# A change to a kernel

A Trainium2 kernel in raw Bass. Each change is traced through the code before it is run; then its result is given, and at the end why.

## The inputs

The reference program's inputs, by name, type and shape:

~~~text
L0_attn_x: float32 [8, 512, 128]
L0_attn_P_q: float32 [16, 128, 64]
L0_attn_P_k: float32 [16, 128, 64]
L0_attn_P_v: float32 [16, 128, 64]
L0_attn_P_o: float32 [16, 128, 64]
L0_ffn_Wqkv: float32 [6, 128, 3072]
L0_ffn_q_scale: float32 [6, 64]
L0_ffn_k_scale: float32 [6, 64]
L0_ffn_Wo: float32 [6, 1024, 128]
L0_ffn_ln_g: float32 [6, 128]
L0_ffn_ln_b: float32 [6, 128]
L0_ffn_W1: float32 [6, 128, 682]
L0_ffn_b1: float32 [6, 682]
L0_ffn_W2: float32 [6, 341, 128]
L0_ffn_b2: float32 [6, 128]
~~~

## The kernel

This version passes the check below. Parts that the changes do not touch are left out, as marked.

~~~python
from contextlib import ExitStack
import numpy as np
import concourse.bass as bass
from concourse import mybir
F32 = mybir.dt.float32
F32R = mybir.dt.float32r
BF16 = mybir.dt.bfloat16
ALU = mybir.AluOpType
ACT = mybir.ActivationFunctionType
AX = mybir.AxisListType
NB = 8
T = 512
D = 128
P = 128
MT = T // P
H = 16
DH = 64
DEPTH = 6
WIN = 32
G = 4
HG = H // G
CQ = HG * DH
WP = T // (2 * WIN)
KW = 3 * WIN
# ... lines 25 to 28 left out
STEPS = H
NEG = -1e30
LN_EPS = 1e-5
def ge(engine, sem, count):
    if isinstance(count, int) and count <= 0:
        return
    engine.wait_ge(sem, count)
# ... lines 36 to 42 left out
        self.par, self.gpar = self.pos % 2, self.g % 2
def at(b, j, lag):
    c = j - lag
    if isinstance(b, int) and not 0 <= b * STEPS + c < NB * STEPS:
        return None
    return At(b, c)
# ... lines 49 to 61 left out
def first_attention(nc, dram, X, ident, banks):
    with ExitStack() as ctx:
        sb = lambda name, shape, dt=F32: ctx.enter_context(nc.sbuf_tensor("f_" + name, shape, dt))
        sem = lambda name: ctx.enter_context(nc.semaphore("f_" + name))
# ... lines 66 to 73 left out
        E = sb("E", [P, 2, MT, T])
        diag_only = sb("diag_only", [P, MT, P])
        ident_b, mask_b, mask_f = sb("ident_b", [P, P], BF16), sb("mask_b", [P, P], BF16), sb("mask_f", [P, P])
        negmax, esum = sb("negmax", [P, 2, MT]), sb("esum", [P, 4, MT])
        ediag, erec = sb("ediag", [P, 2, MT]), sb("erec", [P, 2, MT])
        prob, prob_all = sb("prob", [P, MT, H]), sb("prob_all", [P, MT, H])
        V = sb("V", [P, MT, H * DH])
        O = sb("O", [P, 2, T])
        OT = sb("OT", [P, 2, MT, P])
# ... lines 83 to 85 left out
        p_y, p_s, p_v, p_t, p_z = banks[0], banks[1:5], banks[5], banks[6], banks[7]
# ... lines 87 to 91 left out
        v_ready, v_out, o_ready, ot_ready, ot_out, z_ready = (sem(n) for n in ("v_ready", "v_out", "o_ready", "ot_ready", "ot_out", "z_ready"))
        sum_ready, stats_ready, aggr_ready, var_ready, rstd_ready, x_out = (sem(n) for n in ("sum_ready", "stats_ready", "aggr_ready", "var_ready", "rstd_ready", "x_out"))
        half_set = sem("half_set")
        with nc.Block() as block:
            @block.sync
            def _(sp):
# ... lines 98 to 102 left out
                with sp.Fori(1, NB) as b:
                    sp.wait_ge(xt_ready, b)
                    sp.dma_start(x_cur[:, :], tokens(X, b)).then_inc(xc_ready, 16)
                sp.wait_ge(xt_ready, NB)
                sp.dma_start(x_cur[:, :], tokens(X, NB - 1)).then_inc(xc_ready, 16)
            @block.tensor
            def _(pe):
                pe.wait_ge(loaded, 96)
                for q in range(4):
                    for h in range(4 * q, 4 * q + 4):
                        ins = pe.matmul(p_s[q][:, h % 4 * P:(h % 4 + 1) * P], pq_sb[:, h * D:(h + 1) * D],
                                        pk_sb[:, h * D:(h + 1) * D], start=True, stop=True)
                    ins.then_inc(m_made, 1)
                def transpose_x(b):
                    ge(pe, xc_ready, b * 16)
                    x = X if isinstance(b, int) and b == 0 else x_cur
                    for i in range(MT):
                        ins = pe.transpose(p_t[:, i * P:(i + 1) * P], x[:, i * P:(i + 1) * P], ident[:, :])
                    ins.then_inc(xt_ready, 1)
# ... lines 122 to 124 left out
                def step(b, j, odd):
                    a = at(b, j, 0)
                    def next_x():
# ... lines 128 to 131 left out
                    def logits():
# ... lines 133 to 143 left out
                    def projected():
                        if a:
# ... lines 146 to 150 left out
                            pe.matmul(p_y[:, :], mh[:, a.pos, :], xl[:, odd, :], start=False, stop=True).then_inc(y_ready, 1)
                    def values():
                        if a and j >= 8:
                            i, half = divmod(j - 8, 2)
# ... lines 155 to 158 left out
                            pe.matmul(p_v[:, :], xh[:, odd, q], pvl[:, c], start=False, stop=True).then_inc(v_ready, 1)
                    def out_projection():
                        o = at(b, j, STEPS)
                        if o and 5 <= j < 13:
                            i, half = divmod(j - 5, 2)
# ... lines 164 to 166 left out
                            for c in range(4):
                                ins = pe.matmul(p_z[:, i * P:(i + 1) * P], OT[:, half, c, :], po_sb[:, 4 * half + c, :],
                                                start=(half + c == 0), stop=(half == 1 and c == 3))
                            ins.then_inc(z_ready, 1)
                    def transposes():
                        o = at(b, j, STEPS)
                        if o and 4 <= j < 12:
# ... lines 174 to 177 left out
                            for c in range(4):
                                ins = pe.transpose(p_t[:, c * P:(c + 1) * P], O[:, j % 2, c * P:(c + 1) * P], ident[:, :])
                            ins.then_inc(ot_ready, 1)
# ... lines 181 to 184 left out
            def _(act):
                act.wait_ge(loaded, 96)
                for q in range(4):
                    act.wait_ge(m_made, q + 1)
                    act.activation(mh[:, 4 * q:4 * q + 4, :], p_s[q][:, :].rearrange("p (a b) -> p a b", a=4),
                                   ACT.Copy, scale=8.0).then_inc(w_hi, 1)
                act.activation(pvh[:, :], pv_sb[:, :], ACT.Copy).then_inc(w_hi, 1)
                def high_x(b, odd):
                    act.wait_ge(xt_ready, b + 1)
                    act.activation(xh[:, odd, :], p_t[:, :], ACT.Copy).then_inc(xh_ready, 1)
                high_x(0, 0)
                def step(b, j, odd):
# ... lines 197 to 199 left out
                    def high_y():
                        if a:
                            act.wait_ge(y_ready, a.k + 1)
                            ge(act, logits_ready, (a.k - 1) * MT)
                            act.activation(yh[:, a.par, :], p_y[:, :], ACT.Copy).then_inc(yh_ready, 1)
                    def exps():
# ... lines 206 to 215 left out
                    def values():
                        if a and j >= 8:
                            i, half = divmod(j - 8, 2)
                            act.wait_ge(v_ready, b * 8 + j - 7)
                            ge(act, o_ready, (b - 1) * 8 + j - 7)
                            act.activation(V[:, i, half * T:half * T + T], p_v[:, :], ACT.Copy).then_inc(v_out, 1)
                    def transposed():
                        o = at(b, j, STEPS)
                        if o and 4 <= j < 12:
                            act.wait_ge(ot_ready, o.batch * 8 + j - 3)
                            ge(act, z_ready, o.batch * 8 + j - 5)
                            act.activation(OT[:, j % 2, :, :], p_t[:, :].rearrange("p (c t) -> p c t", c=4),
                                           ACT.Copy).then_inc(ot_out, 1)
# ... lines 229 to 232 left out
            def _(pool):
                pool.memset(mhalf[:, :], -0.5).then_inc(half_set, 1)
                pool.wait_ge(half_set, 1)
                def step(b, j, odd):
                    o = at(b, j, STEPS)
                    if o and 3 <= j < 11:
                        i, half = divmod(j - 3, 2)
                        pool.wait_ge(v_out, o.batch * 8 + j - 2)
# ... lines 241 to 251 left out
            def _(dve):
                dve.wait_ge(loaded, 96)
                dve.tensor_copy(mask_b[:, :], mask_f[:, :]).then_inc(masks_made, 1)
                dve.tensor_copy(ident_b[:, :], ident[:, :]).then_inc(masks_made, 1)
# ... lines 256 to 262 left out
                def low_x(b, odd):
                    dve.wait_ge(xh_ready, b + 1)
                    dve.tensor_tensor(xl[:, odd, :], p_t[:, :], xh[:, odd, :].bitcast(F32), ALU.subtract).then_inc(xl_ready, 1)
                low_x(0, 0)
                def step(b, j, odd):
# ... lines 268 to 275 left out
                    def diagonals():
                        g = at(b, j, F_DIAGONAL)
                        if g:
                            for i in range(MT):
# ... lines 280 to 283 left out
                                dve.scalar_tensor_tensor(diag_only[:, i, :], E[:, g.par, i, i * P:(i + 1) * P], 1.0, ident[:, :], ALU.mult,
                                                         ALU.mult, accum_out=ediag[:, g.par, i:i + 1]).then_inc(diag_ready, 1)
                    def maxima():
                        s = at(b, j, F_LOGITS)
                        if s:
                            for i in range(MT):
# ... lines 290 to 292 left out
                                dve.tensor_reduce(negmax[:, s.par, i:i + 1], p_s[i][:, 0:(i + 1) * P], AX.X, ALU.max,
                                                  negate=True).then_inc(max_ready, 1)
                    def probs():
                        r = at(b, j, F_PROB)
                        if r:
                            dve.reciprocal(erec[:, r.par, :], esum[:, r.pos % 4, :]).then_inc(rec_ready, 1)
                            dve.wait_ge(rec_ready, r.k + 1)
                            dve.wait_ge(diag_ready, (r.k + 1) * MT)
                            dve.tensor_tensor(prob[:, :, r.pos], ediag[:, r.par, :], erec[:, r.par, :],
# ... lines 302 to 306 left out
                    def norms():
                        o = at(b, j, STEPS)
                        if o and j == 13:
                            dve.wait_ge(z_ready, (o.batch + 1) * 8)
                            ge(dve, x_out, o.batch)
                            dve.tensor_tensor(xn[:, :], tokens(X, o.batch), p_z[:, :], ALU.add).then_inc(sum_ready, 1)
                            dve.wait_ge(sum_ready, o.batch + 1)
                            statistics(dve, xn, st, ag, ve, stats_ready, aggr_ready, var_ready, o.batch)
                        if o and j == 14:
                            normalise(dve, xn, ag, rstd, rstd_ready, tokens(X, o.batch), x_out, o.batch)
                    for stage in (diagonals, low_y, maxima, norms, probs):
                        stage()
                every_step(dve, step, STEPS)
def statistics(dve, x, st, ag, ve, stats_ready, aggr_ready, var_ready, n):
    for i in range(MT):
        ins = dve.bn_stats(st[:, i, :], x[:, i * D:(i + 1) * D])
    ins.then_inc(stats_ready, 1)
    dve.wait_ge(stats_ready, n + 1)
    dve.memset(ve[:, :], 0.0)
    for i in range(MT):
        ins = dve.bn_aggr(ag[:, i, :], st[:, i, :])
    ins.then_inc(aggr_ready, 1)
    dve.wait_ge(aggr_ready, n + 1)
    dve.tensor_scalar(ve[:, :], ag[:, :, 1], LN_EPS, None, ALU.add).then_inc(var_ready, 1)
def normalise(dve, x, ag, rstd, rstd_ready, out, done, n):
    dve.wait_ge(rstd_ready, n + 1)
    for i in range(MT):
        ins = dve.tensor_scalar(out[:, i * D:(i + 1) * D], x[:, i * D:(i + 1) * D], ag[:, i, 0:1], rstd[:, i:i + 1],
                                ALU.subtract, ALU.mult)
    ins.then_inc(done, 1)
class Weights:
    def __init__(self, nc, ctx):
        sb = lambda name, shape: ctx.enter_context(nc.sbuf_tensor(name, shape, F32))
        self.qkv = sb("w_qkv", [P, G, 3 * CQ])
        self.scales = sb("w_scales", [P, 2, DH])
        self.out = sb("w_out", [P, 8, D])
        self.w1 = sb("w_w1", [P, 2 * DI])
        self.w2 = sb("w_w2", [P, NF, D])
        self.cols = sb("w_cols", [P, 2 + 2 * NF])
        self.b2 = sb("w_b2", [P, D])
    def attention_loads(self, dram, layer):
        return ((self.qkv[:, :, :], dram["qkv"][layer]),
                (self.scales[:, :, :], dram["scales"][layer].partition_broadcast(P)))
    def feed_forward_loads(self, dram, layer):
# ... lines 351 to 357 stand in the diff
        made[name] = ctx.enter_context(nc.sbuf_tensor("a_" + name, shape, dt))
    for n in ("wh", "wl"):
        sb(n, [P, G, 3 * CQ], F32R)
# ... lines 361 to 368 stand in the diff
    sb("xs", [P, T])
    for n in ("xh", "xl"):
        sb(n, [P, 2, XC], F32R)
    sb("sq", [P, 2 * CQ])
    for n in ("ssq", "ssqc", "rn"):
        sb(n, [P, 2, 2 * HG])
    for n in ("u", "v", "r"):
        sb(n, [P, 2, 2 * CQ])
    sb("QK", [P, 2, 4, XC])
    for n in ("V_even", "V_odd"):
        sb(n, [P, G, MT, CQ])
    sb("E", [P, 2, 4, KW])
    sb("PN", [P, 2, 4, KW])
    for n in ("negmax", "esum", "erec"):
        sb(n, [P, 2, 4])
    sb("PT", [KW, 2, 4, P])
    sb("OT", [P, 2, 2, T])
    return made
def attention_constants(nc, dram, ctx, A, ident):
    sem = lambda name: ctx.enter_context(nc.semaphore("c_" + name))
    loaded, zeroed, made = sem("loaded"), sem("zeroed"), sem("made")
    with nc.Block() as block:
        @block.sync
        def _(sp):
            for dst, src in ((A["tabs_c"][:, :, :, :], "rot_cos"), (A["tabs_s"][:, :, :, :], "rot_sin"),
                             (A["masks_f"][:, :, :], "windows")):
                sp.dma_start(dst, dram[src]).then_inc(loaded, 16)
        @block.gpsimd
        def _(pool):
            pool.memset(A["minus_half"][:, :], -0.5).then_inc(zeroed, 1)
            pool.memset(A["QK"][:, :, :, 0:WIN], 0.0).then_inc(zeroed, 1)
            pool.wait_ge(zeroed, 2)
        @block.vector
# ... lines 402 to 410 stand in the diff
        if act:
            act.activation(A["wh"][:, g, :], w.qkv[:, g, :], ACT.Copy).then_inc(S["aw_hi"], 1)
        if dve:
            dve.wait_ge(S["aw_hi"], g + 1)
            dve.tensor_tensor(A["wl"][:, g, :], w.qkv[:, g, :], A["wh"][:, g, :].bitcast(F32), ALU.subtract)
    if dve and groups[1] == G:
        rot_c, rot_s, tabs_c, tabs_s = A["rot_c"], A["rot_s"], A["tabs_c"], A["tabs_s"]
        dve.tensor_tensor(rot_c[:, :, :, :].rearrange("p m s f -> p m (s f)"),
                          tabs_c[:, :, :, :].rearrange("p m s f -> p m (s f)"),
                          w.scales[:, :, :].rearrange("p s f -> p (s f)").unsqueeze(1).to_broadcast([P, MT, 2 * DH]),
                          ALU.mult)
        swap = lambda x: x.rearrange("p s (h f) -> p s h f", h=2)
# ... lines 423 to 436 stand in the diff
            for dst, src in w.feed_forward_loads(dram, layer) + w.attention_loads(dram, layer):
                sp.dma_start(dst, src).then_inc(S["weights"], 16)
            moved = [0, 0]
            for b in range(NB):
                for j in range(STEPS):
                    a = at(b, j, 0)
                    if j == 0:
                        sp.wait_ge(S["xt"], b + 1)
                        sp.dma_start(x_cur[:, :], tokens(X, min(b + 1, NB - 1))).then_inc(S["xc"], 16)
                    done = S[f"v_moved{a.par}"]
                    sp.wait_ge(S["v_out"], a.k + 1)
                    ge(sp, done, moved[a.par])
                    sp.dma_start(V_odd[0:64, a.g, a.m, :], V_even[64:P, a.g, a.m, :]).then_inc(done, 16)
                    if a.m:
                        sp.dma_start(V_odd[64:KW, a.g, a.m - 1, :], V_even[0:WIN, a.g, a.m, :]).then_inc(done, 16)
                    moved[a.par] += 32 if a.m else 16
            for i in range(2):
                sp.wait_ge(S[f"v_moved{i}"], moved[i])
            sp.wait_ge(S["xc"], 16 * NB)
            sp.wait_ge(S["weights"], 96)
        @block.tensor
        def _(pe):
            def transpose_x(b):
# ... lines 460 to 477 stand in the diff
                        pe.matmul(p_qk[a.par][:, :], xh[:, odd, m], wh[:, g, 0:2 * CQ], start=True, stop=False)
                        pe.matmul(p_qk[a.par][:, :], xl[:, odd, m], wh[:, g, 0:2 * CQ], start=False, stop=False)
                        pe.matmul(p_qk[a.par][:, :], xh[:, odd, m], wl[:, g, 0:2 * CQ], start=False, stop=True).then_inc(S["qk"], 1)
# ... lines 481 to 493 stand in the diff
                        ins.then_inc(S["v"], 1)
                def outputs():
                    o = at(b, j, LAG_O)
                    if o:
                        pe.wait_ge(S["pt_out"], o.k + 1)
# ... lines 499 to 512 stand in the diff
                    if y:
                        pe.wait_ge(S["o_out"], y.k - y.m + 2 * (y.m // 2) + 2)
                        if y.pos == 0:
                            ge(pe, S["x_out"], y.batch)
                        i = y.m
                        for hp in range(2):
                            ins = pe.matmul(p_y[:, i * P:(i + 1) * P], OT[:, y.gpar, hp, i * P:(i + 1) * P],
                                            w.out[:, 2 * y.g + hp, :], start=(y.pos + hp == 0),
                                            stop=(y.g == G - 1 and hp == 1), skip_group_check=True)
                        ins.then_inc(S["y"], 1)
                def transpose_probs():
                    t = at(b, j, LAG_PT)
                    if t:
                        pe.wait_ge(S["pn"], t.k + 1)
                        ge(pe, S["pt_out"], t.k)
                        for n in range(4):
                            ins = pe.transpose(p_p[0:KW, n * P:(n + 1) * P], PN[:, t.par, n, :], ident[:, :])
                        ins.then_inc(S["pt"], 1)
                def transpose_qk():
                    t = at(b, j, LAG_T)
                    if t:
                        pe.wait_ge(S["r"], t.k + 1)
                        ge(pe, S["qk_out"], t.k)
                        for c in range(4):
                            ins = pe.transpose(p_t[:, c * P:(c + 1) * P], r[:, t.par, c * P:(c + 1) * P], ident[:, :])
                        ins.then_inc(S["qkt"], 1)
                def logits():
                    s = at(b, j, LAG_S)
                    if s:
# ... lines 542 to 557 stand in the diff
        @block.scalar
        def _(act):
# ... lines 560 to 567 stand in the diff
            def step(b, j, odd):
                a = at(b, j, 0)
                def next_x():
# ... lines 571 to 595 stand in the diff
                    o = at(b, j, LAG_O)
                    if o:
# ... lines 598 to 604 stand in the diff
                    if t:
                        act.wait_ge(S["pt"], t.k + 1)
                        ge(act, S["o"], t.k - 1)
                        act.activation(PT[:, t.par, :, :], p_p[0:KW, :].rearrange("p (n q) -> p n q", n=4),
                                       ACT.Copy).then_inc(S["pt_out"], 1)
                def queries_and_keys():
                    t = at(b, j, LAG_T)
                    if t:
                        act.wait_ge(S["qkt"], t.k + 1)
                        ge(act, S["logits"], t.k - t.m - 4)
# ... lines 615 to 628 stand in the diff
                        ge(pool, S["qkt"], a.k - 1)
                        heads = lambda x: x.rearrange("p (h f) -> p h f", f=DH)
                        pool.tensor_tensor(heads(r[:, a.par, :]), heads(u[:, a.par, :]),
                                           rn[:, a.par, :].unsqueeze(2).to_broadcast([P, 2 * HG, DH]),
                                           ALU.mult).then_inc(S["r"], 1)
                def power():
                    a = at(b, j, 0)
                    if a:
                        pool.wait_ge(S["red"], a.k + 1)
# ... lines 638 to 651 stand in the diff
        def _(dve):
            def split_x(b, odd):
                dve.wait_ge(S["xs"], b + 1)
                dve.tensor_copy(xh[:, odd, WIN:XC], xs[:, :]).then_inc(S["xh"], 1)
                dve.wait_ge(S["xh"], b + 1)
                dve.tensor_tensor(xl[:, odd, WIN:XC], xs[:, :], xh[:, odd, WIN:XC].bitcast(F32),
                                  ALU.subtract).then_inc(S["xl"], 1)
            dve.memset(xs[:, 0:1], 0.0).then_inc(S["x_pad"], 1)
            split_x(0, 0)
            def step(b, j, odd):
                a = at(b, j, 0)
                def next_x():
# ... lines 664 to 677 stand in the diff
                        view = lambda x: x.rearrange("p (s h f) -> p s h f", s=2, h=HG)
# ... lines 679 to 685 stand in the diff
                        tab = rot_s[:, c.m, :, :].rearrange("p s (t f) -> p s t f", t=2).unsqueeze(2).to_broadcast([P, 2, HG, 2, DH // 2])
# ... lines 687 to 693 stand in the diff
                        dve.tensor_tensor(u[:, c.par, :], u[:, c.par, :], v[:, c.par, :], ALU.add).then_inc(S["u"], 1)
                def norms():
                    if a:
                        dve.wait_ge(S["sq"], a.k + 1)
# ... lines 698 to 708 stand in the diff
                        dve.reciprocal(erec[:, s.par, :], esum[:, s.par, :]).then_inc(S["rec"], 1)
                def residual():
                    y = at(b, j, LAG_Y)
# ... lines 712 to 718 stand in the diff
                  "logits r qkt sq qk v max red u u_rot rec rn v_rot summed x_out").split()
def semaphores(nc, ctx, prefix, names):
    made = {n: ctx.enter_context(nc.semaphore(prefix + n)) for n in names}
    return made, list(made.values())
def clear(nc, sems):
    for s in sems:
        nc.sync.sem_clear(s)
    nc.all_engine_barrier()
def feed_forward(nc, dram, X, ident, banks, A, w, layer, S):
    with ExitStack() as ctx:
        sb = lambda name, shape, dt=F32: ctx.enter_context(nc.sbuf_tensor("d_" + name, shape, dt))
        w1h, w1l = sb("w1h", [P, 2 * DI], F32R), sb("w1l", [P, 2 * DI], F32R)
        minus_half = sb("minus_half", [P, MT])
        x_cur, y = A["x_cur"], A["sq"]
        xs, xn = A["v"][:, 0, :], A["r"][:, 0, :]
        st, ag = sb("st", [P, MT, 6]), sb("ag", [P, MT, 2])
        ve, rstd = sb("ve", [P, MT]), sb("rstd", [P, MT])
        xt, xh, xl = sb("xt", [P, T]), sb("xh", [P, T], F32R), sb("xl", [P, T], F32R)
        gate, h = sb("gate", [P, NF, T]), sb("h", [P, NF, T])
        p_x, p_n, p_h, p_y = banks[0], banks[1], banks[2:6], banks[7]
        p_r = banks[6]
        def every_batch(engine, step):
            for n in range(4):
                step(n)
            with engine.Fori(4, NB) as n:
                step(n)
            for n in range(NB, NB + 3):
                step(n)
        def run_stages(n, stages):
            for stage, lag in stages:
                if not isinstance(n, int) or 0 <= n - lag < NB:
                    stage(n - lag)
        with nc.Block() as block:
            @block.sync
            def _(sp):
                sp.dma_start(w.out[:, :, :], dram["wo"][layer]).then_inc(S["weights"], 16)
                with sp.Fori(1, NB) as b:
                    sp.wait_ge(S["xt"], b)
                    sp.dma_start(x_cur[:, :], tokens(X, b)).then_inc(S["xc"], 16)
                sp.wait_ge(S["weights"], 16)
            @block.tensor
            def _(pe):
                def transpose_x(b):
                    ge(pe, S["xc"], b * 16)
                    ge(pe, S["xs"], b)
                    x = X if isinstance(b, int) and b == 0 else x_cur
                    for i in range(MT):
                        ins = pe.transpose(p_x[:, i * P:(i + 1) * P], x[:, i * P:(i + 1) * P], ident[:, :])
                    ins.then_inc(S["xt"], 1)
                def back(b):
                    pe.wait_ge(S["xs"], b + 1)
                    ge(pe, S["normed"], b)
                    for i in range(MT):
                        ins = pe.transpose(p_n[:, i * P:(i + 1) * P], xs[:, i * P:(i + 1) * P], ident[:, :])
                    ins.then_inc(S["back"], 1)
                def again(b):
                    pe.wait_ge(S["normed"], b + 1)
                    ge(pe, S["affine"], b)
                    for i in range(MT):
                        ins = pe.transpose(p_r[:, i * P:(i + 1) * P], xn[:, i * P:(i + 1) * P], ident[:, :])
                    ins.then_inc(S["again"], 1)
                def up(b):
# ... lines 781 to 783 left out
                    for c, (o, n) in enumerate(FCH):
                        for part in range(2):
                            bank = p_h[2 * (c % 2) + part]
                            if c >= 2:
                                pe.wait_ge(S["h"] if part else S["gate"], NF * b + c - 1)
                            col = slice(DI * (1 - part) + o, DI * (1 - part) + o + n)
                            pe.matmul(bank[0:n, :], w1h[:, col], xh[:, :], start=True, stop=False)
                            pe.matmul(bank[0:n, :], w1l[:, col], xh[:, :], start=False, stop=False)
                            pe.matmul(bank[0:n, :], w1h[:, col], xl[:, :], start=False, stop=True).then_inc(S["up"], 1)
                def down(b):
                    ge(pe, S["x_out"], b)
                    for c, (o, n) in enumerate(FCH):
                        pe.wait_ge(S["h"], b * NF + c + 1)
                        for i in range(MT):
                            ins = pe.matmul(p_y[:, i * P:(i + 1) * P], h[0:n, c, i * P:(i + 1) * P], w.w2[0:n, c, :],
                                            start=(c + i == 0), stop=(c == NF - 1), skip_group_check=True)
                    ins.then_inc(S["down"], 1)
# ... lines 801 to 804 left out
            def _(act):
                def shift(b):
# ... lines 807 to 809 left out
                    act.activation(xs[64:P, 1:T], p_x[64:P, 0:T - 1], ACT.Copy).then_inc(S["xs"], 1)
# ... lines 811 to 824 left out
                act.activation(w1h[:, :], w.w1[:, :], ACT.Copy).then_inc(S["w_hi"], 1)
# ... lines 826 to 828 left out
            def _(pool):
                pool.memset(minus_half[:, :], -0.5).then_inc(S["const_made"], 1)
                pool.wait_ge(S["const_made"], 1)
                def power(b):
                    pool.wait_ge(S["var"], b + 1)
                    pool.tensor_tensor(rstd[:, :], ve[:, :], minus_half[:, :], ALU.pow).then_inc(S["rstd"], 1)
# ... lines 835 to 838 left out
            def _(dve):
                def products(b):
                    for c, (o, n) in enumerate(FCH):
# ... lines 842 to 844 left out
                        dve.scalar_tensor_tensor(h[0:n, c, :], p_h[2 * (c % 2) + 1][0:n, :],
                                                 w.cols[0:n, 3 + 2 * c:4 + 2 * c], gate[0:n, c, :], ALU.add,
# ... lines 847 to 857 left out
                def residual(b):
                    dve.wait_ge(S["down"], b + 1)
                    dve.tensor_tensor(y[:, :].rearrange("p (i d) -> p i d", d=D), p_y[:, :].rearrange("p (i d) -> p i d", d=D),
                                      w.b2[:, :].unsqueeze(1).to_broadcast([P, MT, D]), ALU.add).then_inc(S["x_out"], 1)
                    dve.wait_ge(S["x_out"], b + 1)
                    dve.tensor_tensor(tokens(X, b), tokens(X, b), y[:, :], ALU.add).then_inc(S["x_added"], 1)
# ... lines 864 to 866 left out
                def step(n):
                    run_stages(n, ((products, 3), (stats, 1), (split, 2), (residual, 3), (norm, 1)))
                    if isinstance(n, int) and n < 4:
                        split_attention_weights(A, w, S, (n, n + 1), dve=dve)
                dve.memset(xs[:, 0:1], 0.0).then_inc(S["pads"], 1)
# ... lines 872 to 874 left out
FEED_FORWARD_SEMS = ("aw_hi weights xc xt xs back normed again affine xl xh gate h up down w_hi w_lo pads const_made var rstd "
                     "stats aggr x_out x_added").split()
def last_norm(nc, X, X0, out):
    with ExitStack() as ctx:
        sb = lambda name, shape: ctx.enter_context(nc.sbuf_tensor("n_" + name, shape, F32))
        sem = lambda name: ctx.enter_context(nc.semaphore("n_" + name))
        y, x0 = sb("y", [P, NB, T]), sb("x0", [P, NB, T])
        x0_loaded, sum_ready = sem("x0_loaded"), sem("sum_ready")
        st, ag = sb("st", [P, NB, MT, 6]), sb("ag", [P, NB, MT, 2])
        ve, rstd, minus_half = sb("ve", [P, NB, MT]), sb("rstd", [P, NB, MT]), sb("minus_half", [P, MT])
        stats_ready, aggr_ready, var_ready, rstd_ready, y_ready, half_set, stored = (
            sem(n) for n in ("stats_ready", "aggr_ready", "var_ready", "rstd_ready", "y_ready", "half_set", "stored"))
        with nc.Block() as block:
            @block.vector
            def _(dve):
                for b in range(NB + 1):
                    if b < NB:
                        dve.wait_ge(x0_loaded, 16)
                        dve.tensor_tensor(X[:, b * T:(b + 1) * T], X[:, b * T:(b + 1) * T], x0[:, b, :],
                                          ALU.add).then_inc(sum_ready, 1)
                        dve.wait_ge(sum_ready, b + 1)
                        statistics(dve, X[:, b * T:(b + 1) * T], st[:, b], ag[:, b], ve[:, b], stats_ready, aggr_ready, var_ready, b)
                    if b:
                        normalise(dve, X[:, (b - 1) * T:b * T], ag[:, b - 1], rstd[:, b - 1], rstd_ready, y[:, b - 1, :], y_ready, b - 1)
            @block.gpsimd
            def _(pool):
                pool.memset(minus_half[:, :], -0.5).then_inc(half_set, 1)
                pool.wait_ge(half_set, 1)
                for b in range(NB):
                    pool.wait_ge(var_ready, b + 1)
                    pool.tensor_tensor(rstd[:, b, :], ve[:, b, :], minus_half[:, :], ALU.pow).then_inc(rstd_ready, 1)
            @block.sync
            def _(sp):
                sp.dma_start(x0[:, :, :], X0.rearrange("p (b t) -> p b t", b=NB)).then_inc(x0_loaded, 16)
                for b in range(NB):
                    sp.wait_ge(y_ready, b + 1)
                    sp.dma_start(out[:, b * MT:(b + 1) * MT, :], y[:, b, :].rearrange("p (n d) -> p n d", d=D)).then_inc(stored, 16)
                sp.wait_ge(stored, 16 * NB)
def build(nc, dram, out):
# ... lines 914 to 920 stand in the diff
            @block.sync
            def _(sp):
                sp.dma_start(ident[:, :], dram["ident"]).then_inc(ident_loaded, 16)
                sp.wait_ge(ident_loaded, 16)
        first_attention(nc, dram, X, ident, banks)
        with ExitStack() as inner:
            w = Weights(nc, inner)
            A = attention_buffers(nc, inner)
            attention_constants(nc, dram, inner, A, ident)
            SA, sa = semaphores(nc, inner, "a_", ATTENTION_SEMS)
            SF, sf = semaphores(nc, inner, "d_", FEED_FORWARD_SEMS)
            kept = inner.enter_context(nc.semaphore("kept"))
            with nc.Block() as block:
                @block.sync
                def _(sp):
                    for dst, src in w.attention_loads(dram, DEPTH - 1) + ((w.out[:, :, :], dram["wo"][DEPTH - 1]),):
                        sp.dma_start(dst, src).then_inc(SF["weights"], 16)
                    sp.dma_start(X0, X[:, :]).then_inc(kept, 16)
                    sp.wait_ge(kept, 16)
                @block.scalar
                def _(act):
                    act.wait_ge(SF["weights"], 48)
                    split_attention_weights(A, w, SF, (0, G), act=act)
                @block.vector
                def _(dve):
                    dve.wait_ge(SF["weights"], 48)
# ... lines 947 to 953 stand in the diff
        last_norm(nc, X, X0, out)
def tables():
    f = np.float32
    i, j = np.arange(P)[:, None], np.arange(P)[None]
    q, k = np.arange(P)[:, None] % 64, np.arange(KW)[None]
    seen = (q <= k) & (k <= q + WIN)
    windows = np.stack([np.concatenate([seen & (k >= WIN)] + [seen] * 3, 1), np.concatenate([seen] * 4, 1)], 1)
    half = np.arange(0, DH, 2, dtype=f)
    inv = f(1) / f(10000.0) ** (half / f(DH))
    t = np.arange(T, dtype=f)
    freqs = np.concatenate([t[:, None] * inv[None]] * 2, 1)
    base = (half + f(0.4 * DH)) / f(1.4 * DH)
    scale = base[None] ** ((t - f(T // 2)) / f(WIN // 2))[:, None]
    scale = np.concatenate([scale] * 2, 1)
    sign = np.where(np.arange(DH) < DH // 2, f(-1), f(1))
    both = lambda x: np.stack([x * scale * f(8.0), x * (f(1) / scale)], 1).reshape(MT, P, 2, DH).transpose(1, 0, 2, 3)
    return {"ident": np.eye(P, dtype=f), "causal": np.where(i >= j, 0, NEG).astype(f),
            "windows": np.where(windows, 0, NEG).astype(f), "rot_cos": both(np.cos(freqs)).astype(f),
            "rot_sin": both(np.sin(freqs) * sign).astype(f)}
def kernel(**inputs):
# ... lines 974 to 977 left out
    qkv = x[f + "Wqkv"].reshape(DEPTH, D, 3, G, CQ).transpose(0, 1, 3, 2, 4).reshape(DEPTH, D, G, 3 * CQ)
# ... lines 979 to 987 left out
    arrays = {
        "x": x["L0_attn_x"].reshape(NB * MT, P, D).transpose(1, 0, 2),
        "pqt": x["L0_attn_P_q"].transpose(2, 0, 1).reshape(DH, H * D),
        "pkt": x["L0_attn_P_k"].transpose(2, 0, 1).reshape(DH, H * D),
        "pv": x["L0_attn_P_v"].transpose(1, 0, 2).reshape(D, H * DH),
# ... lines 993 to 999 left out
    dram = {n[3:]: nc.dram_tensor(n, a.shape, F32, kind="ExternalInput").ap() for n, a in arrays.items()}
    out = nc.dram_tensor("out", (P, NB * MT, D), F32, kind="ExternalOutput").ap()
    build(nc, dram, out)
    r = run_bass_kernel_spmd(nc, [arrays], core_ids=[0])
    got = np.asarray(r.results[0]["out"])
    return np.ascontiguousarray(got.transpose(1, 0, 2)).reshape(NB, T, D)
~~~

## The check

Each version is built for the chip and then run in the instruction-level simulator with its race detector on. The run must end, and the outputs must be finite and agree with the reference within bounds. A version can fail by a data race, a semaphore race, a deadlock, NaN or inf, wrong values, a read of memory that it has not written, or a refusal by the build. The simulator fills memory that was never written with NaN and refuses most reads of bytes that still belong to an earlier tile.

## Change 1, to the kernel above

~~~diff
--- before.py
+++ after.py
@@ -351,7 +351,7 @@
         return ((self.w1[:, :], dram["w1"][layer]), (self.w2[:, :, :], dram["w2"][layer]),
                 (self.cols[:, :], dram["cols"][layer]), (self.b2[:, :], dram["b2"][layer].partition_broadcast(P)))
 XT_STEP = 5
-LAG_R, LAG_T, LAG_S, LAG_E, LAG_PT, LAG_O, LAG_Y = 1, 3, 5, 6, 8, 9, 11
+LAG_T, LAG_S, LAG_PT, LAG_O, LAG_Y = 2, 5, 6, 7, 8
 def attention_buffers(nc, ctx):
     made = {}
     def sb(name, shape, dt=F32):
@@ -361,8 +361,8 @@
     for n in ("tabs_c", "tabs_s", "rot_c", "rot_s"):
         sb(n, [P, MT, 2, DH])
     sb("masks_f", [P, 2, 4 * KW])
-    sb("masks", [P, 2, 4 * KW], F32R)
-    sb("ident_r", [P, P], F32R)
+    sb("masks", [P, 2, 2 * KW], BF16)
+    sb("ident_b", [P, P], BF16)
     sb("minus_half", [P, 2 * HG])
     sb("first_exp", [P, 1])
     sb("x_cur", [P, T])
@@ -402,9 +402,9 @@
         def _(dve):
             for n in ("xh", "xl"):
                 dve.memset(A[n][:, :, 0:WIN + 2].bitcast(F32), 0.0).then_inc(made, 1)
-            dve.tensor_copy(A["ident_r"][:, :], ident[:, :]).then_inc(made, 1)
+            dve.tensor_copy(A["ident_b"][:, :], ident[:, :]).then_inc(made, 1)
             dve.wait_ge(loaded, 48)
-            dve.tensor_copy(A["masks"][:, :, :], A["masks_f"][:, :, :]).then_inc(made, 1)
+            dve.tensor_copy(A["masks"][:, :, :], A["masks_f"][:, :, 0:2 * KW]).then_inc(made, 1)
             dve.wait_ge(made, 4)
 def split_attention_weights(A, w, S, groups, act=None, dve=None):
     for g in range(*groups):
@@ -423,14 +423,16 @@
         for m in range(MT):
             dve.tensor_tensor(swap(rot_s[:, m, :, :]), swap(tabs_s[:, m, :, :]), swap(w.scales[:, :, :])[:, :, ::-1, :],
                               ALU.mult)
-def windowed_attention(nc, X, ident, banks, A, w, dram, layer, S):
-    wh, wl, rot_c, rot_s, masks, ident_r, minus_half = (
-        A[n] for n in ("wh", "wl", "rot_c", "rot_s", "masks", "ident_r", "minus_half"))
+def windowed_attention(nc, X, ident, psum, banks, A, w, dram, layer, S):
+    wh, wl, rot_c, rot_s, masks, ident_b, minus_half = (
+        A[n] for n in ("wh", "wl", "rot_c", "rot_s", "masks", "ident_b", "minus_half"))
     x_cur, xs, xh, xl, sq, ssq, ssqc, rn, u, v, r = (
         A[n] for n in ("x_cur", "xs", "xh", "xl", "sq", "ssq", "ssqc", "rn", "u", "v", "r"))
     QK, V_even, V_odd, E, PN, negmax, esum, erec, PT, OT = (
         A[n] for n in ("QK", "V_even", "V_odd", "E", "PN", "negmax", "esum", "erec", "PT", "OT"))
-    p_qk, p_v, p_t, p_s, p_p, p_o, p_y = banks[0:2], banks[2], banks[3], banks[4], banks[5], banks[6], banks[7]
+    p_qk, p_vo, p_t, p_p, p_y = banks[0:2], banks[2], banks[5], banks[6], banks[7]
+    p_s = psum[:, 3:5, 0:2 * KW]
+    p_x = p_qk[1 - XT_STEP % 2]
     with nc.Block() as block:
         @block.sync
         def _(sp):
@@ -460,18 +462,21 @@
                 ge(pe, S["xc"], b * 16)
                 x = X if isinstance(b, int) and b == 0 else x_cur
                 for i in range(MT):
-                    ins = pe.transpose(p_v[:, i * P:(i + 1) * P], x[:, i * P:(i + 1) * P], ident[:, :])
+                    ins = pe.transpose(p_x[:, i * P:(i + 1) * P], x[:, i * P:(i + 1) * P], ident[:, :])
                 ins.then_inc(S["xt"], 1)
             def step(b, j, odd):
                 a = at(b, j, 0)
                 def next_x():
                     if a and j == XT_STEP:
-                        ge(pe, S["v_out"], a.k)
+                        ge(pe, S["sq"], a.k)
+                        ge(pe, S["v_rot"], a.k)
                         transpose_x(b + 1)
                 def project():
                     if a:
                         if j == 0:
                             pe.wait_ge(S["xl"], b + 1)
+                        if j == XT_STEP + 1:
+                            pe.wait_ge(S["xs"], b + 2)
                         ge(pe, S["sq"], a.k - 1)
                         ge(pe, S["v_rot"], a.k - 1)
                         m, g = slice(WIN + a.m * P, WIN + (a.m + 1) * P), a.g
@@ -481,13 +486,11 @@
                 def values():
                     if a:
                         g = a.g
-                        ge(pe, S["v_out"], a.k)
-                        if j in (0, XT_STEP):
-                            pe.wait_ge(S["xs"], b + 1 + (j > 0))
+                        ge(pe, S["o_out"], a.k - LAG_O + 1)
                         c = slice(2 * CQ, 3 * CQ)
                         for n in range(1 + (a.m == MT - 1)):
                             m = slice((a.m + n) * P, (a.m + n) * P + (WIN if n else P))
-                            to = p_v[0:WIN if n else P, n * CQ:(n + 1) * CQ]
+                            to = p_vo[0:WIN if n else P, n * CQ:(n + 1) * CQ]
                             pe.matmul(to, xh[:, odd, m], wh[:, g, c], start=True, stop=False)
                             pe.matmul(to, xl[:, odd, m], wh[:, g, c], start=False, stop=False)
                             ins = pe.matmul(to, xh[:, odd, m], wl[:, g, c], start=False, stop=True)
@@ -499,14 +502,15 @@
                         pe.wait_ge(S["v_out"], o.k - o.m + 4)
                         pe.wait_ge(S["v_moved0"], (o.group + 1) * 48)
                         pe.wait_ge(S["v_moved1"], (o.group + 1) * 64)
-                        ge(pe, S["o_out"], o.k)
+                        if a:
+                            pe.wait_ge(S["v_out"], a.k)
                         half, hp = divmod(o.m, 2)
                         for n in range(4):
                             V = (V_odd if n % 2 else V_even)[0:KW, o.g, 2 * half + n // 2, :]
                             for h in range(2):
-                                q, c = slice(64 * h, 64 * h + 64), hp * P + 64 * h
-                                ins = pe.matmul(p_o[q, n * 64:(n + 1) * 64], V[:, c:c + DH], PT[:, o.par, n, q],
-                                                start=True, stop=True)
+                                q, c, side = slice(64 * h, 64 * h + 64), hp * P + 64 * h, 64 * ((h + n) % 2)
+                                ins = pe.matmul(p_vo[q, n * 64:(n + 1) * 64], V[:, c:c + DH],
+                                                PT[:, o.par, n, side:side + 64], start=True, stop=True)
                         ins.then_inc(S["o"], 1)
                 def output_projection():
                     y = at(b, j, LAG_Y)
@@ -542,16 +546,22 @@
                         half, hp = divmod(s.m, 2)
                         pe.wait_ge(S["qk_out"], s.k - s.m + 2 * half + 2)
                         ge(pe, S["exp"], s.k)
-                        pe.matmul(p_s[:, 0:4 * KW], ident_r[:, :], masks[:, int(half > 0), :], start=True, stop=True)
+                        sides = (slice(0, 64), slice(64, P))
+                        for n in range(2):
+                            for h in range(2):
+                                q = sides[h]
+                                pe.matmul(p_s[sides[(h + n) % 2], n, :], ident_b[q, q], masks[q, int(half > 0 or n > 0), :],
+                                          start=True, stop=True)
                         for n in range(4):
                             first = 64 * (4 * half + n)
                             for h in range(2):
-                                q = slice(64 * h, 64 * h + 64)
-                                ins = pe.matmul(p_s[q, n * KW:(n + 1) * KW], QK[q, s.gpar, hp, WIN + first:WIN + first + 64],
+                                q = sides[h]
+                                ins = pe.matmul(p_s[sides[(h + n) % 2], n % 2, n // 2 * KW:(n // 2 + 1) * KW],
+                                                QK[q, s.gpar, hp, WIN + first:WIN + first + 64],
                                                 QK[q, s.gpar, 2 + hp, first:first + KW], start=False, stop=True,
                                                 skip_group_check=True)
                         ins.then_inc(S["logits"], 1)
-                for stage in (project, next_x, outputs, transpose_probs, transpose_qk, values, logits, output_projection):
+                for stage in (project, next_x, logits, outputs, transpose_probs, transpose_qk, values, output_projection):
                     stage()
             transpose_x(0)
             every_step(pe, step, LAG_Y + 1)
@@ -560,8 +570,8 @@
             def shift_x(b):
                 act.wait_ge(S["xt"], b + 1)
                 ge(act, S["xl"], b)
-                act.activation(xs[0:64, :], p_v[0:64, :], ACT.Copy)
-                act.activation(xs[64:P, 1:T], p_v[64:P, 0:T - 1], ACT.Copy).then_inc(S["xs"], 1)
+                act.activation(xs[0:64, :], p_x[0:64, :], ACT.Copy)
+                act.activation(xs[64:P, 1:T], p_x[64:P, 0:T - 1], ACT.Copy).then_inc(S["xs"], 1)
             act.activation(A["first_exp"][:, :], minus_half[:, 0:1], ACT.Exp)
             act.wait_ge(S["x_pad"], 1)
             shift_x(0)
@@ -571,25 +581,24 @@
                     if a and j == XT_STEP:
                         shift_x(b + 1)
                 def values():
-                    v_ = at(b, j, 1)
-                    if v_:
-                        act.wait_ge(S["v"], v_.k + 1)
-                        ge(act, S["o"], v_.k - v_.m - 12)
-                        if v_.m == MT - 1:
-                            act.activation(V_odd[64:KW, v_.g, v_.m, :], p_v[0:WIN, CQ:], ACT.Copy)
-                        act.activation(V_even[:, v_.g, v_.m, :], p_v[:, 0:CQ], ACT.Copy).then_inc(S["v_out"], 1)
+                    if a:
+                        act.wait_ge(S["v"], a.k + 1)
+                        ge(act, S["o"], a.k - a.m - 12)
+                        if a.m == MT - 1:
+                            act.activation(V_odd[64:KW, a.g, a.m, :], p_vo[0:WIN, CQ:], ACT.Copy)
+                        act.activation(V_even[:, a.g, a.m, :], p_vo[:, 0:CQ], ACT.Copy).then_inc(S["v_out"], 1)
                 def squares():
                     if a:
                         act.wait_ge(S["qk"], a.k + 1)
                         ge(act, S["summed"], a.k)
                         act.activation(sq[:, :], p_qk[a.par][:, :], ACT.Square).then_inc(S["sq"], 1)
                 def exps():
-                    s = at(b, j, LAG_E)
+                    s = at(b, j, LAG_S)
                     if s:
                         act.wait_ge(S["max"], s.k + 1)
                         ge(act, S["pn"], s.k - 1)
                         for n in range(4):
-                            ins = act.activation(E[:, s.par, n, :], p_s[:, n * KW:(n + 1) * KW], ACT.Exp,
+                            ins = act.activation(E[:, s.par, n, :], p_s[:, n % 2, n // 2 * KW:(n // 2 + 1) * KW], ACT.Exp,
                                                  bias=negmax[:, s.par, n:n + 1], accum_out=esum[:, s.par, n:n + 1])
                         ins.then_inc(S["exp"], 1)
                 def outputs():
@@ -598,7 +607,7 @@
                         act.wait_ge(S["o"], o.k + 1)
                         ge(act, S["y"], o.k - o.m - 4)
                         half, hp = divmod(o.m, 2)
-                        act.activation(OT[:, o.gpar, hp, 4 * 64 * half:4 * 64 * (half + 1)], p_o[:, 0:4 * 64],
+                        act.activation(OT[:, o.gpar, hp, 4 * 64 * half:4 * 64 * (half + 1)], p_vo[:, 0:4 * 64],
                                        ACT.Copy).then_inc(S["o_out"], 1)
                 def probs():
                     t = at(b, j, LAG_PT)
@@ -615,14 +624,14 @@
                         c = WIN + t.m * P
                         act.activation(QK[:, t.gpar, :, c:c + P], p_t[:, :].rearrange("p (h t) -> p h t", h=4),
                                        ACT.Copy).then_inc(S["qk_out"], 1)
-                for stage in (values, exps, next_x, squares, queries_and_keys, outputs, probs):
+                for stage in (squares, next_x, outputs, exps, probs, queries_and_keys, values):
                     stage()
             every_step(act, step, LAG_Y + 1)
         @block.gpsimd
         def _(pool):
             def step(b, j, odd):
                 def units():
-                    a = at(b, j, LAG_R)
+                    a = at(b, j, 0)
                     if a:
                         pool.wait_ge(S["u"], a.k + 1)
                         pool.wait_ge(S["rn"], a.k + 1)
@@ -638,14 +647,14 @@
                         ge(pool, S["r"], a.k - 1)
                         pool.tensor_tensor(rn[:, a.par, :], ssqc[:, a.par, :], minus_half[:, :], ALU.pow).then_inc(S["rn"], 1)
                 def probs():
-                    s = at(b, j, LAG_E)
+                    s = at(b, j, LAG_S)
                     if s:
                         pool.wait_ge(S["rec"], s.k + 1)
                         ge(pool, S["pt"], s.k - 1)
                         pool.tensor_tensor(PN[:, s.par, :, :], E[:, s.par, :, :],
                                            erec[:, s.par, :].unsqueeze(2).to_broadcast([P, 4, KW]),
                                            ALU.mult).then_inc(S["pn"], 1)
-                for stage in (units, power, probs):
+                for stage in (probs, power, units):
                     stage()
             every_step(pool, step, LAG_Y + 1)
         @block.vector
@@ -664,14 +673,14 @@
                     if a and j == XT_STEP + 1:
                         split_x(b + 1, 1 - odd)
                 def maxima():
-                    s = at(b, j, LAG_E)
+                    s = at(b, j, LAG_S)
                     if s:
                         dve.wait_ge(S["logits"], s.k + 1)
                         ge(dve, S["exp"], s.k - 1)
-                        dve.tensor_reduce(negmax[:, s.par, :], p_s[:, 0:4 * KW].rearrange("p (n k) -> p n k", n=4), AX.X,
+                        dve.tensor_reduce(negmax[:, s.par, :].rearrange("p (i b) -> p b i", b=2), p_s.rearrange("p b (i k) -> p b i k", i=2), AX.X,
                                           ALU.max, negate=True).then_inc(S["max"], 1)
                 def cosines():
-                    c = at(b, j, LAG_R)
+                    c = at(b, j, 0)
                     if c:
                         dve.wait_ge(S["sq"], c.k + 1)
                         ge(dve, S["r"], c.k - 1)
@@ -679,7 +688,7 @@
                         tab = rot_c[:, c.m, :, :].unsqueeze(2).to_broadcast([P, 2, HG, DH])
                         dve.tensor_tensor(view(u[:, c.par, :]), view(p_qk[c.par][:, :]), tab, ALU.mult).then_inc(S["u_rot"], 1)
                 def sines():
-                    c = at(b, j, LAG_R)
+                    c = at(b, j, 0)
                     if c:
                         ge(dve, S["u"], c.k - 1)
                         halves = lambda x: x.rearrange("p (s h t f) -> p s h t f", s=2, h=HG, t=2)
@@ -687,7 +696,7 @@
                         dve.tensor_tensor(halves(v[:, c.par, :]), halves(p_qk[c.par][:, :])[:, :, :, ::-1, :], tab,
                                           ALU.mult).then_inc(S["v_rot"], 1)
                 def add():
-                    c = at(b, j, LAG_R)
+                    c = at(b, j, 0)
                     if c:
                         dve.wait_ge(S["u_rot"], c.k + 1)
                         dve.wait_ge(S["v_rot"], c.k + 1)
@@ -698,11 +707,13 @@
                         ge(dve, S["red"], a.k - 1)
                         dve.tensor_reduce(ssq[:, a.par, :], sq[:, :].rearrange("p (h f) -> p h f", f=DH), AX.X,
                                           ALU.add).then_inc(S["summed"], 1)
+                def clamp():
+                    if a:
                         dve.wait_ge(S["summed"], a.k + 1)
                         ge(dve, S["rn"], a.k - 1)
                         dve.tensor_scalar(ssqc[:, a.par, :], ssq[:, a.par, :], 1e-24, None, ALU.max).then_inc(S["red"], 1)
                 def reciprocals():
-                    s = at(b, j, LAG_E)
+                    s = at(b, j, LAG_S)
                     if s:
                         dve.wait_ge(S["exp"], s.k + 1)
                         ge(dve, S["pn"], s.k - 1)
@@ -712,7 +723,7 @@
                     if y and y.pos == STEPS - 1:
                         dve.wait_ge(S["y"], y.k + 1)
                         dve.tensor_tensor(tokens(X, y.batch), tokens(X, y.batch), p_y[:, :], ALU.add).then_inc(S["x_out"], 1)
-                for stage in (maxima, cosines, sines, add, reciprocals, norms, next_x, residual):
+                for stage in (maxima, norms, cosines, clamp, sines, reciprocals, add, next_x, residual):
                     stage()
             every_step(dve, step, LAG_Y + 1)
 ATTENTION_SEMS = ("x_pad xs xc weights xt xh xl qk_out pt_out v_out v_moved0 v_moved1 o_out o y pn pt exp "
@@ -914,7 +925,8 @@
     with ExitStack() as ctx:
         X = ctx.enter_context(nc.sbuf_tensor("X", [P, NB * T], F32))
         ident = ctx.enter_context(nc.sbuf_tensor("ident", [P, P], F32))
-        banks = [ctx.enter_context(nc.psum_tensor(f"bank{i}", [P, 512], F32)) for i in range(8)]
+        psum = ctx.enter_context(nc.psum_tensor("bank", [P, 8, 512], F32))
+        banks = [psum[:, i, :] for i in range(8)]
         X0 = nc.dram_tensor("x0_kept", (P, NB * T), F32).ap()
         ident_loaded = ctx.enter_context(nc.semaphore("ident_loaded"))
         with nc.Block() as block:
@@ -947,7 +959,7 @@
                     split_attention_weights(A, w, SF, (0, G), dve=dve)
             clear(nc, sf)
             with nc.Fori(0, DEPTH) as layer:
-                windowed_attention(nc, X, ident, banks, A, w, dram, layer, SA)
+                windowed_attention(nc, X, ident, psum, banks, A, w, dram, layer, SA)
                 clear(nc, sa)
                 feed_forward(nc, dram, X, ident, banks, A, w, layer, SF)
                 clear(nc, sf)
~~~

### Trace

1. The hunks in order.
- Lags become T 2, S 5, PT 6, O 7, Y 8. R and E are dropped.
- `masks` shrinks to BF16 [P,2,192]. `ident_r` becomes `ident_b` BF16, and the constant copies follow.
- The banks are remapped: `p_vo` is bank 2 (values and attention outputs), `p_s` is banks 3 and 4, `p_t` is bank 5, `p_p` is bank 6, `p_y` is bank 7, and `p_x` is `p_qk[0]`.
- PE: `next_x` waits on `sq` and `v_rot`. `project` gains an `xs` wait at j=6. `values` waits on `o_out`. `outputs` gains a wait on `v_out` only `if a:` and drops its `o_out` wait. The logits use swapped sides. The stage order changes.
- ACT, Pool and DVE: new lags, orders and `p_s` indices. `clamp` is split off.
- `psum` becomes one [P,8,512] tensor and the banks become views of it.

2. Masks. Window n goes to bank slot `n % 2`, columns `n // 2 * KW`. Bank 3 holds windows 0 and 2, bank 4 holds 1 and 3. With half=0, n=0 takes index 0, which is [first, seen]. Everything else takes [seen, seen]. `windows` repeats every 64 rows, so the swapped output side does not alter the mask. The copy of columns 0:192 supplies both. `ident_b` and `masks` are written in `attention_constants`, before the first read, and `dve.wait_ge(made, 4)` still counts two memsets and two copies. This closes.

3. Row tiles. The Trainium skill on PSUM warns that two row tiles writing one bank × quadrant collide. In bank 3, h=0 (row tile 0) writes partitions 0–63 and h=1 writes 64–127. In bank 4 the pairing is reversed. Windows n and n+2 have the same parity, so each quadrant has one row tile throughout. The mask with `start=True` covers all 192 columns of both halves before QK accumulates with `start=False`. The values are right.

4. Reduction and outputs. `negmax` is viewed as "p (i b) -> p b i", so n = 2i+b, which matches bank b, slot i. The `exps` reads use the same rule. After the transpose, head h of window n sits in PT columns 64*((h+n)%2), which is `side`. Shapes are K=96, M=64, N=64. Operands are legal: PSUM reads by DVE and ACT, fp32 in PSUM.

5. `p_x` in `p_qk[0]`. At j=5, `project` writes `p_qk[1]`. Bank 0 was last used by j=4, and `ge(pe, S["sq"], a.k)` with `v_rot` at a.k covers its readers. Cosines precede sines on the in-order DVE. At j=6, `pe.wait_ge(S["xs"], b + 2)` holds the next write until `shift_x(b+1)` has read. For batch 0, `xl` ≥ 1 follows `xs`. The last batch still transposes b+1=8 with `xc` ≥ 128, which SP supplies. This closes.

6. Could the new order deadlock? Take middle step k.
- PE logits(k-5) need `exp` ≥ k-5 (ACT, step k-1) and at most `qk_out` k-3 (ACT item k-4, step k-2).
- PE outputs(k-7) need `pt_out` k-6 and `v_out` k, both from ACT step k-1.
- PE transposes need `pn` k-5 and `r` k-1 from Pool step k-1.
- PE values(k) need `o_out` k-6, from ACT outputs(k-7) in step k. That follows only squares(k) and the x shift, whose PE sources come earlier in the step.
- ACT exps(k-5) need DVE maxima, the first DVE stage. DVE reciprocals need those exps, and Pool probs need the reciprocals. Pool power and units follow, needing `red`, `u` and `rn`.

There is no cycle.

7. `p_vo`, steady state. At step k, outputs(k-7) wait for `v_out` ≥ k, so values(k-1) has been copied out. Values(k) wait for `o_out` ≥ k-6, so outputs(k-7) has been copied out. Both directions close while `a` exists.

8. `p_vo`, tail: outputs over outputs. `values` is gone, and so is its `o_out` wait. Step 130 writes outputs(123). The wait `pt_out` ≥ 124 comes from ACT probs(123) at step 129. ACT outputs(122) stands before it in the list `squares, next_x, outputs, exps, probs, ...`. ACT is strict FIFO, and `pt_out` counts its completion, so the old read is over. This closes, and the same holds for the other tail steps.

9. `p_vo`, tail: outputs over the last values. There are 128 items. Step 127 is the last with `a`, since `at` returns None at b=8, j=0, lag 0. PE values(127) write `p_vo[0:128, 0:256]` and, because m=3, `p_vo[0:32, 256:512]`. ACT reads both in its `values` stage and increments `v_out` to 128.

At step 128, o.k=121, m=1, group 30. PE's waits before writing `p_vo[q, n*64:(n+1)*64]` are:
- logits(123): `qk_out` ≥ 120+2+2=124 and `exp` ≥ 123;
- outputs(121): `pt_out` ≥ 122, `v_out` ≥ 121-1+4=124, `v_moved0` ≥ 31*48=1488, `v_moved1` ≥ 31*64=1984;
- `if a: pe.wait_ge(S["v_out"], a.k)` is skipped, because a is None.

The meaning of m and group is confirmed by the move totals. Even items move 16+32=48 per group and odd items 32+32=64.

10. Does any of those waits imply ACT values(127)? ACT step 127 runs squares(127), outputs(120), exps(122), probs(121), queries_and_keys(125), values(127).
- `exp` 123 is exps(122), before the values stage.
- `pt_out` 122 is probs(121), also before it.
- `qk_out` 124 is item 123, at ACT step 125.
- `v_out` 124 is item 123.
- The move counts belong to group 30, items up to 123.
- PE's last wait in step 127, output_projection(119), is `o_out` ≥ 120.

None of them reaches values(127). The next ACT increment after it, `o_out` for 121, itself depends on the write in question. So PE may overwrite columns 0:256 of bank 2 while ACT still reads them. Nothing orders the two, and the access is also same bank, same quadrants.

11. Was this hole present before? Formerly values used bank 2 and outputs bank 6, so the two never met. The sharing is new, and this boundary occurs at the end of attention in the first layer. In time, only output_projection(119) and logits(123) on PE separate the two while ACT makes two copies. A detector based on ordering has the pair regardless of timing.

12. Remaining places. E, PN, PT and OT keep waits by item number. QK overwrite waits `logits` ≥ t.k-t.m-4. `p_s` rewriting waits for `exp` ≥ s.k, and maxima precede exps through `max`. `clamp` waits for `summed`. PSUM is exactly 8 banks. No second fault appears.

13. Forecast: the values, shapes and steady state hold. The missing `v_out` ≥ 128 at step 128 leaves PE's write of `p_vo` unordered with ACT's read of the last values. A data race in the first layer's tail is the expected failure. The remaining doubt is whether the left-out `every_step` adds an order there.

Verdict before the run: it fails with a data race (chance of passing: 10 in 100).

### Result

The version failed with a data race.

~~~text
PsumBankConflict: PSUM bank conflict (core 0): Activation READ(bank) and the earlier PE WRITE(bank) both use PSUM bank 2, partitions 0-31, and nothing orders them: the earlier instruction is PE instruction #3204 and engine Activation is only synchronized with PE instructions through #3198.
Prior Instruction I-7716 :  PE Matmult out=[dt.float32@bank_set+1024:[[4096, 128], [1, 256]]] in=[dt.float32r@a_wl_set+512:[[3072, 128], [1, 256]], dt.float32r@a_xh_set+128:[[1088, 128], [1, 128]]] start_tensor_calc=False stop_tensor_calc=True tile_size=(128, 128) tile_position=(0, 0)  update:S[a_v]++1
Current Instruction I-11209 : ACT Activation wait:S[a_v]>=1 out=[dt.float32@a_V_even_set:[[4096, 128], [1, 256]]] in=[dt.float32@bank_set+1024:[[4096, 128], [1, 256]], 0, 1, 0] func=ActivationFunctionType.Copy  update:S[a_v_out]++1
~~~

## Trying a fix

The message names the head, not the tail of step 9. The PE write uses `a_wl_set+512` and `a_xh_set+128`: g=0, m=1, so values(1). The Activation copies bank 2 into `a_V_even_set` after `a_v` >= 1: values(0). Six matmuls separate #3198 from #3204: project(1) and values(1). The change replaced `ge(pe, S["v_out"], a.k)` in `values` by `ge(pe, S["o_out"], a.k - LAG_O + 1)`, whose count a.k-6 is not positive through item 6, so `ge` returns. The `v_out` wait in `outputs` starts only at step 7, against step 7's claim. Both waits are needed in `values`. The mirror slip, `if a:` in `outputs`, leaves step 128 without `v_out` >= 128; it needs the full count NB * STEPS.

~~~diff
--- before.py
+++ after.py
@@ -487,4 +487,5 @@
                     if a:
                         g = a.g
+                        ge(pe, S["v_out"], a.k)
                         ge(pe, S["o_out"], a.k - LAG_O + 1)
                         c = slice(2 * CQ, 3 * CQ)
@@ -503,6 +504,5 @@
                         pe.wait_ge(S["v_moved0"], (o.group + 1) * 48)
                         pe.wait_ge(S["v_moved1"], (o.group + 1) * 64)
-                        if a:
-                            pe.wait_ge(S["v_out"], a.k)
+                        pe.wait_ge(S["v_out"], a.k if a else NB * STEPS)
                         half, hp = divmod(o.m, 2)
                         for n in range(4):
~~~

In steps 1 to 6 `values` now waits for the previous copy out of bank 2; from step 7 `outputs` already waits for that count, so no new dependency arises there. From step 128, `v_out` >= 128 orders the last copy before `outputs`. ACT values(127) needs only `v` 128 and `o` 112, both available earlier, so no cycle appears. The remaining risk is a second fault hidden behind this early stop, or an assumption about the left-out `every_step`. Chance of passing: 86 in 100.

The patched version passed the check.

The run confirms that the patched version passes, not that each hunk was needed: the tail wait was not run alone, and nothing ran on a chip. The patch cures the fault. From step 7 the wait in `values` only repeats the one in `outputs`. It gives up the unsafe overlap of steps 1 to 6 and that of step 128; bank 2 stays shared, and the printed code shows no other place to mend.

## Why change 1 failed

The PSUM page of the Trainium skill gives the rule: a TensorE write and a ScalarE read in one bank and quadrant must be ordered. Before the change, `ge(pe, S["v_out"], a.k)` in `values` did this for every item after the first, and the outputs had a bank of their own. A chip is exposed too: colliding readers mostly get wrong data, and an early write replaces the values.

The trace in hindsight. The forecast had the right kind of failure at a different place: steps 8 to 10 look at the tail, but the message names items 0 and 1.

Step 7 is false where it says "Both directions close while `a` exists". At k=1 to 6 `o` is None. The steady state was walked, the first steps were not.

Step 6 has a slip that changes nothing: `r` k-1 comes from units(k-2), which at lag 0 runs in Pool step k-2, not k-1.

Step 12 is false: "No second fault appears". Step 13's claim for the steady state leaves the first steps out, and the tail failure that it expected was not the one reported.

The tail fault of step 9 follows from the printed code unless the left-out `every_step` adds an order there, and no run showed it by itself. The patched version does not have it, since it waits there for `v_out` ≥ 128. The failing run shows that the left-out `every_step` adds no order between the two accesses that the message names, at the start; it says nothing about the tail.

To carry over. When a buffer's reuse wait is moved from the stage that writes it into a lagged stage under a condition, walk the first steps, before the lagged stage exists, as well as the tail. Check there that a wait, or a chain of them, still orders each write after the reads of what it overwrites; in `ge`, a count that is not positive orders nothing.
